# A change to a kernel

A Trainium2 kernel in raw Bass. Each change is traced through the code before it is run; then its result is given, and at the end why.

## The inputs

From the reference program:

~~~python
kernel_name = 'mk_xattn_ffn_d4_seqx_r8_a59b2f'
~~~

The reference program's inputs, by name, type and shape:

~~~text
x: float32 [32, 128, 128]
ctx_1024: float32 [32, 128, 128]
L0_xattn_Wg: float32 [128, 8]
L0_xattn_bg: float32 [8]
L0_xattn_W1: float32 [8, 128, 512]
L0_xattn_b1: float32 [8, 512]
L0_xattn_W2: float32 [8, 512, 128]
L0_xattn_b2: float32 [8, 128]
L0_ffn_centroids: float32 [8, 128]
L0_ffn_routing_bias: float32 [8]
L0_ffn_Wfc_r: float32 [8, 512, 128]
L0_ffn_Wproj_r: float32 [8, 128, 512]
L0_ffn_Wfc_sh: float32 [2, 512, 128]
L0_ffn_Wproj_sh: float32 [2, 128, 512]
L1_xattn_Wq: float32 [128, 128]
L1_xattn_bq: float32 [128]
L1_xattn_Wk: float32 [128, 128]
L1_xattn_bk: float32 [128]
L1_xattn_Wv: float32 [128, 128]
L1_xattn_bv: float32 [128]
L1_xattn_Wo: float32 [128, 128]
L1_xattn_bo: float32 [128]
L1_ffn_gate_w: float32 [8, 128]
L1_ffn_fc1_w: float32 [8, 512, 128]
L1_ffn_fc1_b: float32 [8, 1, 512]
L1_ffn_fc2_w: float32 [8, 512, 128]
L1_ffn_fc2_b: float32 [8, 1, 128]
L2_xattn_w_concat: float32 [128, 128]
L2_ffn_weight: float32 [128, 128]
L2_ffn_bias: float32 [128]
L3_xattn_Wq: float32 [16, 128, 8]
L3_xattn_Wk: float32 [16, 128, 8]
L3_xattn_Wv: float32 [16, 128, 8]
L3_xattn_Wo: float32 [128, 128]
L3_ffn_router_w: float32 [32, 128]
L3_ffn_router_bias: float32 [32]
L3_ffn_gate_w: float32 [32, 128, 128]
L3_ffn_up_w: float32 [32, 128, 128]
L3_ffn_down_w: float32 [32, 128, 128]
L3_ffn_sgate_w: float32 [512, 128]
L3_ffn_sup_w: float32 [512, 128]
L3_ffn_sdown_w: float32 [128, 512]
~~~

## The kernel

This version passes the check below. Parts that the changes do not touch are left out, as marked.

~~~python
from contextlib import ExitStack
import numpy as np
import concourse.bass as bass
from concourse import mybir
F32 = mybir.dt.float32
F32R = mybir.dt.float32r
BF16 = mybir.dt.bfloat16
F16 = mybir.dt.float16
FP8 = mybir.dt.float8e4
U32 = mybir.dt.uint32
ALU = mybir.AluOpType
ACT = mybir.ActivationFunctionType
AX = mybir.AxisListType
D = 128
TILES = 32
N = TILES * D
CH = 512
CHUNKS = N // CH
TPC = CH // D
PAIRS = CHUNKS // 2
EPS = 1e-5
EP = 40
# ... lines 23 to 28 stand in the diff
BIG = 1e30
class Counter:
    def __init__(self, sem, base, per, slots):
        self.sem, self.base, self.per, self.slots = sem, base, per, slots
        self.credit = per * slots
    def done(self, i):
        return i * self.per + (self.base + self.per * (1 + self.slots))
    def free(self, i):
        return i * self.per + (self.base + self.per)
class Chain:
    def __init__(self, sem):
        self.sem, self.count = sem, 0
# ... lines 41 to 44 left out
class Core:
    def __init__(self, nc, ctx):
        self.nc, self.ctx, self.counters, self.chains = nc, ctx, {}, {}
        self.passed = ctx.enter_context(nc.semaphore("s_passed"))
    def sb(self, name, shape, dt=F32, ctx=None):
        return (ctx or self.ctx).enter_context(self.nc.sbuf_tensor(name, shape, dt))
    def ps(self, name, ctx, shape=(128, CH), dt=F32):
        return ctx.enter_context(self.nc.psum_tensor(name, list(shape), dt))
    def counter(self, name, items, per=1, slots=2):
        if name not in self.counters:
            self.counters[name] = [self.ctx.enter_context(self.nc.semaphore(f"s_{name}")), 0]
        sem, base = self.counters[name]
        self.counters[name][1] += (items + slots) * per
        return Counter(sem, base, per, slots)
# ... lines 59 to 62 left out
def cols(i, n=CH):
    return bass.ds(i * n, n)
def mm3(pe, out, ah, al, bh, bl, start=True, stop=True):
    pe.matmul(out, ah, bh, start=start, stop=False)
    pe.matmul(out, ah, bl, start=False, stop=False)
    return pe.matmul(out, al, bh, start=False, stop=stop)
def spread(ap, n):
    return ap.unsqueeze(2).to_broadcast([ap.shape[0], ap.shape[1], n])
class Weights:
    def __init__(self, k, name, kind, w_dram, ctx):
        self.columns = 3 * D if kind == "swiglu" else 8 * D
# ... lines 74 to 87 left out
        there, high, both = self.fetched[0], self.first_high, self.first_split
# ... lines 89 to 95 left out
def make_select(k, pool):
# ... lines 97 to 99 left out
    for part in range(3):
        made(pool, pool.affine_select(out=sel, in_=sel, compare_op=ALU.not_equal, fill=1.0,
                                      base=-EP * part, pattern=[[-1, MAXE], [0, D]], channel_multiplier=1))
def setup_phase(k, x, ctxT, router_w, router_b, logits):
    nc = k.nc
    with ExitStack() as here:
        stage = k.sb("ctx_stage", [128, 2, CH], F32, here)
# ... lines 107 to 109 left out
        loaded = k.counter("loaded", 4, 16)
# ... lines 111 to 118 left out
        def _(sp):
            sp.nop().then_inc(loaded.sem, loaded.credit)
            for a in arrived:
                sp.nop().then_inc(a.sem, a.credit)
            sp.dma_start(wr[:], router_w).then_inc(loaded.sem, 16)
            sp.dma_start(br[:], router_b.partition_broadcast(128)).then_inc(loaded.sem, 16)
            with sp.Fori(0, PAIRS) as it:
                for u in range(2):
                    c = it * 2 + u
                    sp.wait_ge(low.sem, low.free(c))
                    sp.sem_inc(k.passed, 1)
                    sp.wait_ge(scored.sem, scored.free(c))
                    sp.sem_inc(k.passed, 1)
                    sp.dma_start(stage[:, u], ctxT[:, cols(c)]).then_inc(arrived[u].sem, 16)
            sp.dma_start(k.X[:, :N // 2], x[:, :N // 2]).then_inc(loaded.sem, 16)
            sp.dma_start(k.X[:, N // 2:], x[:, N // 2:]).then_inc(loaded.sem, 16)
            sp.wait_ge(loaded.sem, loaded.done(3))
# ... lines 136 to 142 left out
        def _(dve):
            for s in (high, low, kept):
                dve.nop().then_inc(s.sem, s.credit)
            dve.wait_ge(loaded.sem, loaded.done(1))
            with dve.Fori(0, PAIRS) as it:
                for u in range(2):
                    c = it * 2 + u
                    dve.wait_ge(arrived[u].sem, arrived[u].done(it))
                    hi, lo = (k.context[:, cols(c, TPC), part, :] for part in range(2))
                    tok = stage[:, u].rearrange("p (t q) -> p t q", q=D)
                    dve.tensor_copy(hi, tok).then_inc(high.sem, 1)
                    dve.wait_ge(high.sem, high.done(c))
                    dve.tensor_tensor(lo, tok, hi.bitcast(F32), ALU.subtract).then_inc(low.sem, 1)
                    dve.wait_ge(scored.sem, scored.done(c))
                    dve.tensor_tensor(
                        logits[:, cols(c, TPC * 8)].rearrange("p (t e) -> p t e", e=8),
                        ps[u][:, :TPC * 8].rearrange("p (t e) -> p t e", e=8),
                        br[:].unsqueeze(1).to_broadcast([128, TPC, 8]), ALU.add).then_inc(kept.sem, 1)
        @block.tensor
        def _(pe):
            pe.nop().then_inc(scored.sem, scored.credit)
            pe.wait_ge(loaded.sem, loaded.done(1))
            with pe.Fori(0, PAIRS) as it:
                for u in range(2):
# ... lines 167 to 169 left out
                    for t in range(TPC):
# ... lines 171 to 173 left out
def norm_phase(k, name, add_y=False, add_xn=False, router=None, quant=None, new_select=False,
               weights=None):
    nc = k.nc
    with ExitStack() as here:
        ystage = k.sb(f"{name}_ystage", [128, 2, CH], F32, here)
        bst = k.sb(f"{name}_bst", [128, 2, TPC, 6], F32, here)
        agg = k.sb(f"{name}_agg", [128, 2, TPC, 2], F32, here)
# ... lines 181 to 184 left out
        xn = k.sb(f"{name}_xn", [128, 4, TPC, D], F32, here)
        xs = k.sb(f"{name}_xs", [128, 2, CH], F32, here)
# ... lines 187 to 198 left out
        normed = k.counter("normed", CHUNKS, slots=4)
        turned = k.counter("turned", CHUNKS, slots=4)
# ... lines 201 to 206 left out
        xn_added = k.counter("xn_added", CHUNKS, slots=4) if add_xn else None
# ... lines 208 to 210 left out
        if router:
# ... lines 212 to 214 left out
            n_loads = 1 if br_dram is None else 2
        if quant:
# ... lines 217 to 222 left out
            x8 = k.sb(f"{name}_x8", [128, 2, CH], FP8, here)
            x16 = k.sb(f"{name}_x16", [128, 2, CH], F16, here)
            o16 = k.sb(f"{name}_o16", [128, 2, CH], F16, here)
        loaded = k.counter("loaded", n_loads, 16) if n_loads else None
# ... lines 227 to 231 left out
        if n_loads:
            @block.sync
            def _(sp):
                sp.nop().then_inc(loaded.sem, loaded.credit)
                if router:
                    sp.dma_start(wr[:], wr_dram).then_inc(loaded.sem, 16)
                    if br_dram is not None:
                        sp.dma_start(br[:], br_dram.partition_broadcast(128)).then_inc(loaded.sem, 16)
                if quant:
                    sp.dma_start(wf[:], w_dram).then_inc(loaded.sem, 16)
                    sp.dma_start(bq[:], b_dram).then_inc(loaded.sem, 16)
                sp.wait_ge(loaded.sem, loaded.done(n_loads - 1))
        @block.scalar
        def _(act):
# ... lines 246 to 248 left out
            if add_y:
                with act.Fori(0, PAIRS) as it:
                    for u in range(2):
                        c = it * 2 + u
                        act.wait_ge(returned.sem, returned.free(c))
                        act.sem_inc(k.passed, 1)
                        act.activation(ystage[:, u], k.Y[:, cols(c)], ACT.Copy).then_inc(staged.sem, 1)
            act.wait_ge(var_eps.sem, var_eps.done(0))
            act.activation(std[:], var[:], ACT.Sqrt).then_inc(rooted.sem, 1)
            with act.Fori(0, PAIRS) as it:
                for u in range(2):
# ... lines 260 to 265 left out
                    if not quant:
                        act.sem_inc(k.passed, 1)
                        act.activation(k.xn[:, 0, cols(c)], psb[u][:], ACT.Copy).then_inc(high.sem, 1)
# ... lines 269 to 275 left out
        def _(pe):
# ... lines 277 to 287 left out
            if n_loads:
                pe.wait_ge(loaded.sem, loaded.done(n_loads - 1))
# ... lines 290 to 331 left out
        def _(dve):
# ... lines 333 to 335 left out
            if n_loads:
                dve.wait_ge(loaded.sem, loaded.done(n_loads - 1))
# ... lines 338 to 344 left out
            with dve.Fori(0, PAIRS) as it:
                chunks = [(u, it * 2 + u) for u in range(2)]
                if add_y:
                    for u, c in chunks:
                        dve.wait_ge(returned.sem, returned.done(c))
                        dve.tensor_tensor(k.X[:, cols(c)], k.X[:, cols(c)], psa[u][:], ALU.add).then_inc(added.sem, 1)
                for u, c in chunks:
# ... lines 352 to 354 left out
                    dve.sem_inc(k.passed, 1)
# ... lines 356 to 358 left out
                for u, c in chunks:
                    dve.wait_ge(stats.sem, stats.done(c))
                    dve.wait_ge(kept_mv.sem, kept_mv.free(c))
                    dve.sem_inc(k.passed, 1)
# ... lines 363 to 386 left out
            def split(i, w):
                chunks = [(u, i * 4 + (2 * w + u)) for u in range(2)]
                for u, c in chunks:
                    dve.wait_ge(taken.sem, taken.done(c))
                    if quant:
                        dve.sem_inc(k.passed, 1)
# ... lines 393 to 395 left out
                        dve.sem_inc(k.passed, 1)
# ... lines 397 to 401 left out
                if quant:
                    for u, c in chunks:
                        dve.wait_ge(rounded.sem, rounded.done(c))
                        dve.tensor_scalar(k.Y[:, cols(c)], o16[:, u], bq[:], None, ALU.add).then_inc(kept.sem, 1)
                if router:
                    for u, c in chunks:
                        dve.wait_ge(scored.sem, scored.done(c))
                        out = logits[:, cols(c, TPC * E)]
                        if br_dram is None:
                            dve.tensor_copy(out, psl[u][:, :TPC * E]).then_inc(kept.sem, 1)
# ... lines 412 to 424 left out
def finish_phase(k, out):
    nc = k.nc
    with ExitStack() as here:
# ... lines 428 to 435 left out
        def _(act):
            act.nop().then_inc(staged.sem, staged.credit)
            with act.Fori(0, PAIRS) as it:
                for u in range(2):
                    c = it * 2 + u
                    act.wait_ge(returned.sem, returned.free(c))
                    act.sem_inc(k.passed, 1)
                    act.activation(ystage[:, u], k.Y[:, cols(c)], ACT.Copy).then_inc(staged.sem, 1)
# ... lines 444 to 455 left out
        def _(dve):
            dve.nop().then_inc(added.sem, added.credit)
            with dve.Fori(0, PAIRS) as it:
                for u in range(2):
                    c = it * 2 + u
                    dve.wait_ge(returned.sem, returned.done(c))
                    dve.tensor_tensor(k.X[:, cols(c)], k.X[:, cols(c)], psa[u][:], ALU.add).then_inc(added.sem, 1)
        @block.sync
        def _(sp):
            sp.nop().then_inc(stored.sem, stored.credit)
            with sp.Fori(0, PAIRS) as it:
                for u in range(2):
                    c = it * 2 + u
                    sp.wait_ge(added.sem, added.done(c))
                    sp.sem_inc(k.passed, 1)
                    sp.dma_start(out[:, cols(c)], k.X[:, cols(c)]).then_inc(stored.sem, 16)
            sp.wait_ge(stored.sem, stored.done(CHUNKS - 1))
def route_phase(k, name, E, top, logits, rule, shared=0, bias=None, cap=None, weights=None):
    nc = k.nc
    W = TILES * E
    with ExitStack() as here:
# ... lines 477 to 486 left out
        loaded = k.counter("loaded", 1, 16) if bias is not None else None
# ... lines 488 to 495 left out
        ready = k.counter("rev_ready", 1)
# ... lines 497 to 509 left out
        def _(sp):
            if bias is not None:
                sp.nop().then_inc(loaded.sem, loaded.credit)
                sp.dma_start(br[:], bias.partition_broadcast(128)).then_inc(loaded.sem, 16)
                sp.wait_ge(loaded.sem, loaded.done(0))
# ... lines 515 to 517 left out
        def _(pool):
            pool.nop().then_inc(ready.sem, ready.credit)
# ... lines 520 to 529 left out
            pool.nop().then_inc(ready.sem, 1)
# ... lines 531 to 545 left out
        def _(pe):
            for s in (pturned, counted):
                pe.nop().then_inc(s.sem, s.credit)
            if cap is not None:
                pe.wait_ge(ready.sem, ready.done(0))
# ... lines 551 to 554 left out
            flat = parts[:].rearrange("p t s e -> p (t s e)")
# ... lines 556 to 564 left out
        def _(dve):
            for s in (shifted, split, pkept, masks_ready):
                dve.nop().then_inc(s.sem, s.credit)
            if bias is not None:
                dve.wait_ge(loaded.sem, loaded.done(0))
# ... lines 570 to 585 left out
            dve.wait_ge(ready.sem, ready.done(0))
# ... lines 587 to 609 left out
            if cap is not None:
# ... lines 611 to 614 left out
                src, dst, s = total[0], total[1], E
                while s < top * W:
                    link(dve, dve.tensor_copy(dst[:, :s], src[:, :s]))
                    link(dve, dve.tensor_tensor(dst[:, s:], src[:, s:], src[:, :top * W - s], ALU.add))
                    src, dst, s = dst, src, 2 * s
# ... lines 620 to 630 left out
            with dve.Fori(0, PAIRS) as it:
                for u in range(2):
                    c = it * 2 + u
                    dve.wait_ge(pturned.sem, pturned.done(c))
                    dve.tensor_copy(k.combT[:, cols(c)], psc[u][:3 * EP, :]).then_inc(pkept.sem, 1)
# ... lines 636 to 638 left out
def moe_phase(k, name, E, kind, weights, b1_dram=None, b2_dram=None):
# ... lines 640 to 644 left out
    Q = WC // 4
    HB = CH if glu else 2 * CH
# ... lines 647 to 649 left out
    half = E // 2
    steps = E * CHUNKS
    with ExitStack() as here:
# ... lines 653 to 665 left out
        loaded = k.counter("loaded", 2 if b1_dram is not None else 0, 16)
        arrived = [k.counter(f"arrived{v}", half, 16) for v in range(2)]
        whigh = k.counter("w_high", 4 * E, slots=8)
        wsplit = k.counter("w_split", 4 * E, slots=8)
# ... lines 670 to 674 left out
        second = k.counter("second_product", steps, slots=RH)
# ... lines 676 to 681 left out
        def sweep(eng, step):
            with eng.Fori(0, half - 1) as i:
                for j in range(STEPS):
                    step(i, j, False)
            for j in range(STEPS):
                step(half - 1, j, True)
# ... lines 688 to 692 left out
        def _(sp):
            sp.nop().then_inc(loaded.sem, loaded.credit)
            for a in arrived:
                sp.nop().then_inc(a.sem, a.credit)
            if b1_dram is not None:
                sp.dma_start(b1[:], b1_dram).then_inc(loaded.sem, 16)
                sp.dma_start(b2[:], b2_dram).then_inc(loaded.sem, 16)
# ... lines 700 to 702 left out
            with sp.Fori(0, half - 1) as i:
                for v in range(2):
                    sp.wait_ge(wsplit.sem, wsplit.free(i * 8 + (4 * v + 11)))
                    sp.sem_inc(k.passed, 1)
                    sp.dma_start(raw[:, v], w_dram[:, bass.ds(i * (2 * WC) + (v + 2) * WC, WC)]) \
                        .then_inc(arrived[v].sem, 16)
        @block.gpsimd
        def _(pool):
            for s in (whigh, wsplit, summed):
                pool.nop().then_inc(s.sem, s.credit)
            def split(i, v, q):
                n = i * 8 + (4 * v + q)
                part = slice(q * Q, q * Q + Q)
                pool.tensor_scalar(wh[:, v % 2, part], raw[:, v % 2, part], 1.0, None, ALU.mult) \
                    .then_inc(whigh.sem, 1)
                pool.wait_ge(whigh.sem, whigh.done(n))
                pool.tensor_tensor(wl[:, v % 2, part], raw[:, v % 2, part],
                                              wh[:, v % 2, part].bitcast(F32), ALU.subtract).then_inc(wsplit.sem, 1)
# ... lines 721 to 725 left out
            def step(i, j, last):
                c, v = j % CHUNKS, j // CHUNKS
                if 1 <= c <= 4 and not (last and v == 1):
                    if c == 1:
# ... lines 730 to 734 left out
                        pool.sem_inc(k.passed, 1)
# ... lines 736 to 739 left out
                pool.tensor_tensor(k.Y[:, c * CH:c * CH + CH], k.Y[:, c * CH:c * CH + CH], yt[:, j % 2],
# ... lines 741 to 743 left out
        def _(pe):
            for s in (first, second, bcast):
                pe.nop().then_inc(s.sem, s.credit)
            def up(i, j):
                c, v = j % CHUNKS, (j // CHUNKS) % 2
                t = i * STEPS + j
                xh, xl = (k.xn[:, part, c * CH:c * CH + CH] for part in range(2))
                if c == 0:
                    pe.wait_ge(wsplit.sem, wsplit.done(i * 8 + (4 * (j // CHUNKS) + 3)))
                for p in range(PER):
# ... lines 754 to 758 left out
                    for f in range(2):
                        w = slice((2 * p + f) * D, (2 * p + f) * D + D)
                        last = mm3(pe, bank[:, f * CH:f * CH + CH], wh[:, v, w], wl[:, v, w], xh, xl)
                    last.then_inc(first.sem, 1)
            def down(i, j):
# ... lines 764 to 766 left out
                pe.matmul(psc[j % 2][:], k.select[:3 * EP, bass.ds(i * (2 * D) + v * D, D)],
                                    k.combT[:, c * CH:c * CH + CH], start=True, stop=True).then_inc(bcast.sem, 1)
                pe.wait_ge(weighed.sem, weighed.free(t))
                for p in range(PER):
                    pe.wait_ge(hsplit.sem, hsplit.done(i * (PER * STEPS) + (PER * j + p)))
                    for f in range(2 if PER == 2 else 1):
                        n = 2 * p + f
                        w = slice(W1 + n * D, W1 + n * D + D)
                        h = slice(n * CH, n * CH + CH)
                        last = mm3(pe, psy[j % 2][:], wh[:, v, w], wl[:, v, w], hh[:, j % RH, h], hl[:, j % RH, h],
# ... lines 777 to 788 left out
        def _(act):
            for s in (shared, gated) + ((hhigh,) if glu else (hidden,)):
                act.nop().then_inc(s.sem, s.credit)
            if b1_dram is not None:
                act.wait_ge(loaded.sem, loaded.done(1))
            def front(i, j):
                t = i * STEPS + j
                if glu:
                    act.wait_ge(first.sem, first.done(t))
                    act.wait_ge(hidden.sem, hidden.free(t))
                    act.activation(gate[:, j % 2], psu[j % 2][:, :CH], func).then_inc(gated.sem, 1)
                    return
                for p in range(PER):
# ... lines 802 to 804 left out
                    act.sem_inc(k.passed, 1)
                    for f in range(2):
                        b = b1[:, bass.ds(i * (2 * FT) + (j // CHUNKS) * FT + 2 * p + f, 1)] if b1_dram is not None \
                            else 0.0
                        last = act.activation(hf[:, p, f * CH:f * CH + CH], psu[p][:, f * CH:f * CH + CH], func, bias=b)
# ... lines 810 to 834 left out
        def _(dve):
# ... lines 836 to 838 left out
            if b1_dram is not None:
                dve.wait_ge(loaded.sem, loaded.done(1))
            def front(i, j):
                t = i * STEPS + j
                if glu:
                    dve.wait_ge(gated.sem, gated.done(t))
                    dve.wait_ge(hsplit.sem, hsplit.free(t))
                    dve.tensor_tensor(hf[:, j % 2], gate[:, j % 2], psu[j % 2][:, CH:], ALU.mult) \
                        .then_inc(hidden.sem, 1)
                    return
                for p in range(PER):
                    n = i * (PER * STEPS) + (PER * j + p)
                    part = slice(p * HB, p * HB + HB)
                    dve.wait_ge(hidden.sem, hidden.done(n))
                    dve.wait_ge(second.sem, second.free(t))
                    dve.tensor_copy(hh[:, j % RH, part], hf[:, p]).then_inc(hhigh.sem, 1)
                    dve.wait_ge(hhigh.sem, hhigh.done(n))
                    dve.tensor_tensor(hl[:, j % RH, part], hf[:, p], hh[:, j % RH, part].bitcast(F32),
# ... lines 857 to 862 left out
            def weigh(i, j):
# ... lines 864 to 867 left out
                if b1_dram is not None:
                    dve.scalar_tensor_tensor(yt[:, j % 2], psy[j % 2][:],
                                                         b2[:, bass.ds(i * 2 + j // CHUNKS, 1)], share[:, j % 2],
# ... lines 871 to 886 left out
def attention_phase(k, name, kind, w_q=None, w_k=None, w_v=None, w_o=None, b_q=None, b_k=None, b_v=None, b_o=None,
                    ctx_tok=None):
    nc = k.nc
    stable = kind == "stablemax"
    project = w_q is not None
    scale = float(np.float32(1.0) / np.float32(np.sqrt(np.float32(HD))))
    BPC = TPC
# ... lines 894 to 902 stand in the diff
        vtmp = k.sb(f"{name}_vtmp", [128, CH], F32, here)
        rot = k.sb(f"{name}_rot", [128, 2, CH], F32, here)
        rs = k.sb(f"{name}_rs", [128, 2, HEADS], F32, here)
        ost = k.sb(f"{name}_ost", [128, 2, D], F32, here)
        ot = k.sb(f"{name}_ot", [128, 2, D], F32, here)
        wo = k.sb(f"{name}_wo", [D, D], F32, here)
        prob = k.Y[:].rearrange("p (s g c) -> p s g c", s=2, g=GROUPS)
        expd = k.scratch[:].rearrange("p (g c) -> p g c", g=GROUPS)
        if project:
# ... lines 912 to 914 left out
        if stable:
            ptmp = k.scratch[:, 2 * CH:3 * CH]
            bias = k.sb(f"{name}_bias", [128, 3], F32, here)
            bo = k.scratch[:, 3 * CH:3 * CH + D]
        else:
            mx = k.sb(f"{name}_mx", [128, 2, 4], F32, here)
        pss = [k.ps(f"{name}_pss{g}", here) for g in range(NB)]
        pst = [] if stable else [k.ps(f"{name}_pst{g}", here) for g in range(2)]
        pso = [k.ps(f"{name}_pso{u}", here) for u in range(2)]
        psm = k.ps(f"{name}_psm", here)
# ... lines 925 to 936 stand in the diff
        tmp_high = k.counter("piece_high", 2 * CHUNKS * project, slots=1)
        mov_ready = k.counter("mov_ready", CHUNKS * project, slots=1)
        stat_ready = k.counter("stat_ready", CHUNKS * project)
        v_taken = k.counter("v_taken", CHUNKS * (not project), slots=1)
        score = k.counter("score", GROUPS * TILES, slots=32)
        curve = k.counter("curve", GROUPS * TILES)
        shift = k.counter("shift", GROUPS * TILES)
        exped = k.counter("exped", GROUPS * TILES)
        tposed = k.counter("tposed", GROUPS * TILES * (not stable), slots=4)
        probs = k.counter("probs", GROUPS * TILES, slots=NB)
        values = k.counter("values", TILES, slots=8)
        padded = k.counter("padded", 2 * TILES, slots=16)
        octets = k.counter("octets", TILES, slots=1)
# ... lines 950 to 956 left out
        xadded = k.counter("xadded", TILES, slots=1)
        bo_added = k.counter("bo_added", int(stable))
        block = here.enter_context(nc.Block())
        def sweep(eng, chunk_piece, scores, item, after_first=None):
            for q in range(4):
                chunk_piece(0, 0, q)
            for g in range(GROUPS):
# ... lines 964 to 966 left out
            def body(i, last):
                for j in range(BODY):
                    if not (last and j >= BPC):
                        chunk_piece(i, 1 + j // BPC, j % BPC)
                    item(i, j, not (last and j == BODY - 1))
            with eng.Fori(0, CHUNKS // 2 - 1) as i:
                body(i, False)
            body(CHUNKS // 2 - 1, True)
        def chunk(i, u):
# ... lines 976 to 986 stand in the diff
                    sp.dma_start(wraw[:, n * D:n * D + D], w).then_inc(loaded.sem, 16)
            if stable:
                for n, b in enumerate((b_q, b_k, b_v)):
# ... lines 990 to 996 stand in the diff
                    c = chunk(i, u)
# ... lines 998 to 1025 stand in the diff
            pool.nop().then_inc(bo_added.sem, bo_added.credit)
            pool.nop().then_inc(padded.sem, padded.credit)
# ... lines 1028 to 1035 stand in the diff
                                                k.X[:].rearrange("p (t d) -> p t d", d=D),
                                                bo.unsqueeze(1).to_broadcast([128, TILES, D]), ALU.add) \
                                                    .then_inc(bo_added.sem, 1)
            with pool.Fori(0, CHUNKS // 2) as i:
                for j in range(BODY):
                    u, b = j // BPC, j % BPC
                    if b == 0:
                        if project:
# ... lines 1044 to 1046 left out
                    for o in range(2):
                        if o == 0:
                            pool.wait_ge(octets.sem, octets.free(i * BODY + j))
                        else:
                            pool.wait_ge(values.sem, values.free(i * BODY + (j + 7)))
                        pool.sem_inc(k.passed, 1)
                        pool.tensor_copy(vpad[:, o, :, 0:HD],
                                                    vx[:, u, b, o * OCT * HD:(o + 1) * OCT * HD]
                                                    .rearrange("p (h d) -> p h d", h=OCT)).then_inc(padded.sem, 1)
        order = (0, 1) if stable else (1, 0)
        @block.tensor
        def _(pe):
# ... lines 1059 to 1065 stand in the diff
            def chunk_piece(i, u, q):
                if not project:
                    return
                c = chunk(i, u)
                n = i * 8 + (4 * u + q)
                pe.wait_ge(piece_out.sem, piece_out.free(n))
                if q == 3:
                    pe.wait_ge(piece_out.sem, piece_out.done(i * 8 + (4 * u + 2)))
                    for t in range(TPC):
# ... lines 1075 to 1078 left out
                w = slice(w * D, w * D + D)
                if q < 2 and order[q] == 0:
                    xh, xl = (k.xn[:, part, cols(c)] for part in range(2))
                else:
                    xh, xl = (k.context[:, cols(c, TPC), part, :] for part in range(2))
                mm3(pe, psm[:], wh[:, w], wl[:, w], xh, xl).then_inc(pieces.sem, 1)
# ... lines 1085 to 1099 stand in the diff
                pe.wait_ge(probs.sem, probs.free(n))
                for h in range(4):
                    last = pe.transpose(pst[g % 2][:, D * h:D * h + D], expd[:, g, D * h:D * h + D], k.ident[:])
                last.then_inc(tposed.sem, 1)
            def times_v(i, j, g):
                n = batch(i, j)
                if g % 2 == 0:
                    pe.wait_ge(padded.sem, padded.done(i * (2 * BODY) + (2 * j + g // 2)))
# ... lines 1108 to 1117 left out
                if g == GROUPS - 1:
# ... lines 1119 to 1132 left out
            def item(i, j, more):
                for g in range(GROUPS):
# ... lines 1135 to 1146 left out
                times_v(i, j, GROUPS - 1)
                if j == BODY - 1:
# ... lines 1149 to 1153 left out
        def _(act):
            for s in (exped, rawtaken, otaken) + ((curve,) if stable else (probs,)):
                act.nop().then_inc(s.sem, s.credit)
            if stable:
                nc.scalar.preload_act_table_set("natural_log_exp_and_others")
                act.wait_ge(loaded.sem, loaded.done(n_loads - 1))
            def chunk_piece(i, u, q):
                if q != 2 or not project:
# ... lines 1162 to 1169 left out
            def scores(i, j, g):
                n = group(i, j, g)
                act.wait_ge(shift.sem, shift.done(n))
                if stable:
                    act.wait_ge(probs.sem, probs.free(i * (BODY * GROUPS) + (j * GROUPS + g + 2)))
# ... lines 1175 to 1188 left out
            def item(i, j, more):
                for g in range(GROUPS):
                    if g == 0 and j > 0:
                        take_raw(i, j - 1)
                    if not stable:
                        act.wait_ge(tposed.sem, tposed.done(group(i, j, g)))
                        act.wait_ge(values.sem, values.free(i * BODY + (j + 6)))
# ... lines 1196 to 1200 left out
                if j == BODY - 1:
                    take_raw(i, j)
                    take(i, j)
            sweep(act, chunk_piece, scores, item)
        @block.vector
        def _(dve):
            for s in (wh_done, wl_done, piece_out, tmp_high, mov_ready, stat_ready, v_taken, shift, inverse,
# ... lines 1208 to 1215 stand in the diff
                dve.wait_ge(wh_done.sem, wh_done.done(0))
                dve.tensor_tensor(wl[:], wraw, wh[:].bitcast(F32), ALU.subtract).then_inc(wl_done.sem, 1)
                dve.wait_ge(wl_done.sem, wl_done.done(0))
            def chunk_piece(i, u, q):
                c = chunk(i, u)
                n = i * 8 + (4 * u + q)
                if q == 2:
                    return
                if q == 3:
                    dve.wait_ge(padded.sem, padded.free(i * (4 * BPC) + (2 * u * BPC + 7)))
                    if project:
                        dve.wait_ge(pieces.sem, pieces.done(n))
                        src = psm[:]
                    else:
                        dve.wait_ge(v_in.sem, v_in.done(c))
                        src = vtmp[:]
                    ins = dve.tensor_copy(vx[:, u % 2], src.rearrange("p (b d) -> p b d", b=BPC))
                    ins.then_inc((piece_out if project else v_taken).sem, 1)
                    return
                if not project:
# ... lines 1236 to 1248 stand in the diff
                        dve.wait_ge(stat_ready.sem, stat_ready.free(i * 2 + (u + 1)))
                    else:
                        dve.wait_ge(mov_ready.sem, mov_ready.done(c))
                    dve.tensor_scalar(ptmp, psm[:], bias[:, q:q + 1], scale if q == 0 else 1.0,
# ... lines 1253 to 1259 stand in the diff
                dve.tensor_tensor(lo, src, hi.bitcast(F32), ALU.subtract).then_inc(ready.sem, 1)
                if not stable:
                    dve.wait_ge(ready.sem, ready.done(c))
                    dve.nop().then_inc(piece_out.sem, 1)
            def front(i, j, g):
                n = group(i, j, g)
                dve.wait_ge(score.sem, score.done(n))
                if stable:
                    dve.wait_ge(curve.sem, curve.free(n))
                    dve.tensor_scalar(rot[:, g % 2], pss[g][:], -1.0, 0.0, ALU.mult, ALU.max).then_inc(shift.sem, 1)
                    return
                s3 = pss[g % 2][:].rearrange("p (h q) -> p h q", h=4)
# ... lines 1272 to 1277 left out
            def back(i, j, g):
                dve.wait_ge(exped.sem, exped.done(group(i, j, g)))
                dve.wait_ge(values.sem, values.free(i * BODY + (j + 6)))
                dve.scalar_tensor_tensor(prob[:, j % 2, g], pss[g][:], 0.0, expd[:, g % 2],
                                                   ALU.max, ALU.add).then_inc(probs.sem, 1)
            def scores(i, j, g):
# ... lines 1284 to 1286 left out
                elif stable and j > 0:
                    back(i, j - 1, GROUPS - 1)
            def normalise(i, j):
# ... lines 1290 to 1293 left out
                dve.reciprocal(rs[:, j % 2], o[:, :, HD]).then_inc(inverse.sem, 1)
                dve.wait_ge(inverse.sem, inverse.done(n))
                dve.wait_ge(oturned.sem, oturned.free(n))
                dve.tensor_tensor(ost[:, j % 2].rearrange("p (h d) -> p h d", d=HD), o[:, :, :HD],
                                            spread(rs[:, j % 2], HD), ALU.mult).then_inc(onorm.sem, 1)
            def add(i, j):
                n = batch(i, j)
                dve.wait_ge(oproj.sem, oproj.done(n))
                dve.tensor_tensor(k.X[:, cols(n, D)], k.X[:, cols(n, D)], psr[:, D:2 * D], ALU.add) \
                    .then_inc(xadded.sem, 1)
            def item(i, j, more):
                if stable and not more:
                    back(i, j, GROUPS - 1)
                for g in range(GROUPS):
# ... lines 1308 to 1313 left out
                if j == BODY - 1:
# ... lines 1315 to 1320 left out
def network(nc, a, out):
    with ExitStack() as ctx:
        k = Core(nc, ctx)
        k.X = k.sb("X", [128, N])
        k.Y = k.sb("Y", [128, N])
        k.xn = k.sb("xn", [128, 2, N], F32R)
        k.context = k.sb("context", [128, TILES, 2, D], F32R)
        k.scratch = k.sb("scratch", [128, N // 2])
        k.combT = k.scratch[:].bitcast(BF16)[:3 * EP, :]
# ... lines 1330 to 1335 stand in the diff
        route_phase(k, "r0", 8, 2, logits(8), "logits")
        with ExitStack() as here:
            w = Weights(k, "m0", "relu", a["L0x_w"], here)
            norm_phase(k, "n0", new_select=True, weights=w)
            moe_phase(k, "m0", 8, "relu", w, a["L0x_b1"], a["L0x_b2"])
        norm_phase(k, "n1", add_y=True, add_xn=True, router=(a["L0f_cT"], None, 8, logits(8)))
# ... lines 1342 to 1348 left out
        with ExitStack() as here:
            w = Weights(k, "m3", "relu", a["L1f_w"], here)
            route_phase(k, "r3", 8, 2, logits(8), "softmax", cap=2 * N // 8, weights=w)
# ... lines 1352 to 1363 left out
def _lay_out(v):
    v = {n: np.asarray(a) for n, a in v.items()}
    def tokens(x):
        return x.reshape(TILES, D, D).transpose(1, 0, 2).reshape(D, N)
# ... lines 1368 to 1387 left out
    laid = {
        "x": tokens(v["x"]), "ctxT": v["ctx_1024"].reshape(N, D).T, "ctx_tok": tokens(v["ctx_1024"]),
# ... lines 1390 to 1405 left out
def kernel(**inputs):
# ... lines 1407 to 1410 left out
    aps = {n[3:]: nc.dram_tensor(n, a.shape, mybir.dt.from_np(a.dtype), kind="ExternalInput").ap()
           for n, a in arrays.items()}
    out = nc.dram_tensor("out_x", (D, N), F32, kind="ExternalOutput").ap()
# ... lines 1414 to 1417 left out
~~~

## The check

Each version is built for the chip and then run in the instruction-level simulator with its race detector on. The run must end, and the outputs must be finite and agree with the reference within bounds. A version can fail by a data race, a semaphore race, a deadlock, NaN or inf, wrong values, a read of memory that it has not written, or a refusal by the build. The simulator fills memory that was never written with NaN and refuses most reads of bytes that still belong to an earlier tile.

## Change 1, to the kernel above

~~~diff
--- before.py
+++ after.py
@@ -23,6 +23,7 @@
 MAXE = 36
 HEADS = 16
 HD = D // HEADS
+PIECES = 3
 GROUPS = HEADS // 4
 OCT = 8
 HR = D // OCT
@@ -894,9 +895,10 @@
     BODY = 2 * BPC
     NB = GROUPS if stable else 2
     with ExitStack() as here:
-        stat = k.sb(f"{name}_stat", [128, 2, 2, CH], F32R, here)
-        mov = k.sb(f"{name}_mov", [128, BPC, 2, D], F32R, here) if project else None
-        ring = k.sb(f"{name}_ring", [128, 2, 2, 2, HEADS, D], F32R, here)
+        flat = k.sb(f"{name}_flat", [128, 2, CH], F32R, here) if project else None
+        mov = k.sb(f"{name}_mov", [128, 2, CH], F32R, here) if project else None
+        stat = k.sb(f"{name}_stat", [128, 2, GROUPS, CH], F32R, here)
+        ring = k.sb(f"{name}_ring", [128, 2, GROUPS, 4, 2 * D], F32R, here)
         vx = k.sb(f"{name}_vx", [128, 2, BPC, HEADS * HD], F32, here)
         vpad = k.select[:].bitcast(F32).rearrange("p (o h w) -> p o h w", o=2, h=OCT)
         oraw = k.sb(f"{name}_oraw", [128, 2, 2 * D], F32, here)
@@ -925,12 +927,14 @@
         psr = k.ps(f"{name}_psr", here)
         n_loads = (5 if stable else 1) + (3 if project else 0)
         loaded = k.counter("loaded", n_loads, 16)
-        masked = [k.counter(f"masked{s}", CHUNKS, 16 * HEADS, slots=1) for s in range(2)]
-        stat_in = [k.counter(f"stat_in{u}", CHUNKS // 2 * (not project), 16, slots=1) for u in range(2)]
+        masked = [k.counter(f"masked{s}", CHUNKS, 16 * 4 * PIECES, slots=1) for s in range(2)]
+        stat_in = [k.counter(f"stat_in{u}", CHUNKS // 2, 16 * PIECES, slots=1) for u in range(2)]
+        mov_out = k.counter("mov_out", CHUNKS, 16 * (1 if project else 2), slots=1)
+        stat_out = k.counter("stat_out", CHUNKS, 16, slots=1)
         v_in = k.counter("v_in", CHUNKS * (not project), 16, slots=1)
         wh_done = k.counter("proj_w_high", int(project))
         wl_done = k.counter("proj_w_low", int(project))
-        zeroed = k.counter("zeroed", 3)
+        zeroed = k.counter("zeroed", 4)
         half_zeroed = k.counter("half_zeroed", 1)
         pieces = k.counter("piece_product", 4 * CHUNKS * project, slots=1)
         piece_out = k.counter("piece_taken", 4 * CHUNKS * project, slots=1)
@@ -976,11 +980,14 @@
             return i * 2 + u
         def batch(i, j):
             return i * BODY + j
+        mov_rows, stat_rows = k.mov_rows, k.stat_rows
+        by_head = mov_rows.rearrange("(g r i) c -> r i g c", r=4, i=HD)
+        by_group = stat_rows.rearrange("(g x) c -> x g c", x=4 * HD)
         def group(i, j, g):
             return i * (BODY * GROUPS) + (j * GROUPS + g)
         @block.sync
         def _(sp):
-            for s in [loaded, v_in] + stat_in + masked:
+            for s in [loaded, v_in, mov_out, stat_out] + stat_in + masked:
                 sp.nop().then_inc(s.sem, s.credit)
             if project:
                 for n, w in enumerate((w_q, w_k, w_v)):
@@ -990,7 +997,7 @@
                     sp.dma_start(bias[:, n:n + 1], b).then_inc(loaded.sem, 16)
                 sp.dma_start(bo, b_o.partition_broadcast(128)).then_inc(loaded.sem, 16)
             sp.dma_start(wo[:], w_o).then_inc(loaded.sem, 16)
-            sp.wait_ge(zeroed.sem, zeroed.done(2))
+            sp.wait_ge(zeroed.sem, zeroed.done(3))
             sp.wait_ge(half_zeroed.sem, half_zeroed.done(0))
             with sp.Fori(0, CHUNKS // 2) as i:
                 for u in range(2):
@@ -998,28 +1005,41 @@
                     if project:
                         sp.wait_ge(mov_ready.sem, mov_ready.done(c))
                         sp.sem_inc(k.passed, 1)
-                        src = mov
+                        sp.dma_start(mov_rows[:, cols(c, 2 * CH)], mov[:].rearrange("p s q -> p (s q)").bitcast(F32)) \
+                            .then_inc(mov_out.sem, 16)
+                        sp.wait_ge(stat_ready.sem, stat_ready.done(c))
+                        sp.sem_inc(k.passed, 1)
+                        sp.dma_start(stat_rows[:, cols(c, 2 * CH)], flat[:].rearrange("p s q -> p (s q)").bitcast(F32)) \
+                            .then_inc(stat_out.sem, 16)
                     else:
-                        sp.wait_ge(score.sem, score.free(i * (2 * GROUPS * BPC) + (u * GROUPS * BPC + 15)))
-                        sp.sem_inc(k.passed, 1)
-                        sp.dma_start(stat[:, u].bitcast(F32), k.xn[:, :, cols(c)].bitcast(F32)) \
-                            .then_inc(stat_in[u].sem, 16)
+                        for part in range(2):
+                            sp.dma_start(mov_rows[:, bass.ds(c * (2 * CH) + part * CH, CH)]
+                                         .rearrange("p (t q) -> p t q", q=D),
+                                         k.context[:, cols(c, TPC), part, :].bitcast(F32)).then_inc(mov_out.sem, 16)
+                        sp.dma_start(stat_rows[:, cols(c, 2 * CH)].rearrange("p (s q) -> p s q", s=2),
+                                     k.xn[:, :, cols(c)].bitcast(F32)).then_inc(stat_out.sem, 16)
                         sp.wait_ge(v_taken.sem, v_taken.free(c))
                         sp.sem_inc(k.passed, 1)
                         sp.dma_start(vtmp[:], ctx_tok[:, cols(c)]).then_inc(v_in.sem, 16)
-                        src = None
+                    sp.wait_ge(mov_out.sem, mov_out.done(c))
                     for half in range(2):
                         sp.wait_ge(score.sem, score.free(i * (4 * 8) + ((2 * u + half) * 8 + 23)))
                         sp.sem_inc(k.passed, 1)
-                        for h in range(HEADS):
-                            rows = slice(h * HD, h * HD + HD)
-                            if src is None:
-                                rows_in = k.context[rows, bass.ds(c * BPC + 2 * half, 2), :, :]
-                            else:
-                                rows_in = mov[rows, 2 * half:2 * half + 2, :, :]
-                            sp.dma_start(ring[rows, half, :, :, h, :].rearrange("p b s q -> p (b s) q").bitcast(F32),
-                                         rows_in.rearrange("p b s q -> p (b s) q").bitcast(F32)
-                                         ).then_inc(masked[half].sem, 16)
+                        for piece, part in enumerate((0, 1, 0)):
+                            for h in range(4):
+                                row = 4 * HD * piece + HD * h
+                                tok = bass.ds(c * (2 * CH) + part * CH + 2 * D * half, 2 * D)
+                                sp.dma_start(ring[row:row + HD, half, :, h, :].bitcast(F32),
+                                             by_head[h][:, :, tok]).then_inc(masked[half].sem, 16)
+                        if half == 0:
+                            sp.wait_ge(stat_out.sem, stat_out.done(c))
+                            sp.wait_ge(score.sem, score.free(i * (2 * GROUPS * BPC) + (u * GROUPS * BPC + 15)))
+                            sp.sem_inc(k.passed, 1)
+                            for piece, part in enumerate((0, 0, 1)):
+                                row = 4 * HD * piece
+                                sp.dma_start(stat[row:row + 4 * HD, u].bitcast(F32),
+                                             by_group[:, :, bass.ds(c * (2 * CH) + part * CH, CH)]) \
+                                    .then_inc(stat_in[u].sem, 16)
         @block.gpsimd
         def _(pool):
             pool.nop().then_inc(zeroed.sem, zeroed.credit)
@@ -1028,8 +1048,10 @@
             pool.memset(vpad.rearrange("p o h w -> p (o h w)"), 0.0).then_inc(zeroed.sem, 1)
             pool.wait_ge(zeroed.sem, zeroed.done(0))
             pool.memset(vpad[:, :, :, HD:HD + 1], 1.0).then_inc(zeroed.sem, 1)
-            pool.memset(ring[:, 0].rearrange("p b l h q -> p (b l h q)").bitcast(F32), 0.0).then_inc(zeroed.sem, 1)
-            pool.wait_ge(zeroed.sem, zeroed.done(2))
+            pool.memset(ring[:, 0].rearrange("p g h q -> p (g h q)").bitcast(F32), 0.0).then_inc(zeroed.sem, 1)
+            pool.memset(stat[4 * HD * PIECES:].rearrange("p s g q -> p (s g q)").bitcast(F32), 0.0) \
+                .then_inc(zeroed.sem, 1)
+            pool.wait_ge(zeroed.sem, zeroed.done(3))
             if stable:
                 pool.wait_ge(loaded.sem, loaded.done(n_loads - 1))
                 pool.tensor_tensor(k.X[:].rearrange("p (t d) -> p t d", d=D),
@@ -1059,7 +1081,7 @@
             for s in (pieces, score, tposed, octets, values, rawturned, oturned, oproj):
                 pe.nop().then_inc(s.sem, s.credit)
             pe.wait_ge(loaded.sem, loaded.done(n_loads - 1))
-            pe.wait_ge(zeroed.sem, zeroed.done(2))
+            pe.wait_ge(zeroed.sem, zeroed.done(3))
             pe.wait_ge(half_zeroed.sem, half_zeroed.done(0))
             if project:
                 pe.wait_ge(wl_done.sem, wl_done.done(0))
@@ -1085,15 +1107,12 @@
             def scores(i, j, g):
                 u, b, half = (j // BPC) % 2, j % BPC, (j // 2) % 2
                 if g == 0:
-                    if project:
-                        pe.wait_ge(stat_ready.sem, stat_ready.done(i * 2 + j // BPC))
-                    else:
-                        pe.wait_ge(stat_in[u].sem, stat_in[u].done(i + j // BODY))
+                    pe.wait_ge(stat_in[u].sem, stat_in[u].done(i + j // BODY))
                     pe.wait_ge(masked[half].sem, masked[half].done(i * 2 + j // BPC))
                 pe.wait_ge((probs if stable else shift).sem, (probs if stable else shift).free(group(i, j, g)))
                 a = slice(b * D, b * D + D)
-                m = ring[:, half, b % 2, :, 4 * g:4 * g + 4, :].rearrange("p l h q -> p l (h q)")
-                mm3(pe, pss[g % NB][:], stat[:, u, 0, a], stat[:, u, 1, a], m[:, 0], m[:, 1]).then_inc(score.sem, 1)
+                pe.matmul(pss[g % NB][:], stat[:, u, g, a], ring[:, half, g, :, D * (b % 2):D * (b % 2) + D],
+                                    start=True, stop=True).then_inc(score.sem, 1)
             def tpose(i, j, g):
                 n = group(i, j, g)
                 pe.wait_ge(exped.sem, exped.done(n))
@@ -1208,8 +1227,7 @@
                       onorm, xadded) + ((probs,) if stable else (curve,)):
                 dve.nop().then_inc(s.sem, s.credit)
             dve.nop().then_inc(half_zeroed.sem, half_zeroed.credit)
-            dve.memset(ring[:, 1].rearrange("p b l h q -> p (b l h q)").bitcast(F32), 0.0) \
-                .then_inc(half_zeroed.sem, 1)
+            dve.memset(ring[:, 1].rearrange("p g h q -> p (g h q)").bitcast(F32), 0.0).then_inc(half_zeroed.sem, 1)
             dve.wait_ge(loaded.sem, loaded.done(n_loads - 1))
             if project:
                 dve.tensor_copy(wh[:], wraw).then_inc(wh_done.sem, 1)
@@ -1236,13 +1254,11 @@
                     return
                 dve.wait_ge(pieces.sem, pieces.done(n))
                 if q == 0:
-                    for m in masked:
-                        dve.wait_ge(m.sem, m.free(c))
-                    hi, lo, ready = mov[:, :, 0, :], mov[:, :, 1, :], mov_ready
+                    dve.wait_ge(mov_out.sem, mov_out.free(c))
+                    hi, lo, ready = mov[:, 0], mov[:, 1], mov_ready
                 else:
-                    dve.wait_ge(score.sem, score.free(i * (2 * GROUPS * BPC) + (u * GROUPS * BPC + 15)))
-                    hi, lo = (stat[:, u % 2, part].rearrange("p (t q) -> p t q", q=D) for part in range(2))
-                    ready = stat_ready
+                    dve.wait_ge(stat_out.sem, stat_out.free(c))
+                    hi, lo, ready = flat[:, 0], flat[:, 1], stat_ready
                 src = psm[:]
                 if stable:
                     if q == 0:
@@ -1253,7 +1269,6 @@
                                                     ALU.add, ALU.mult).then_inc(piece_out.sem, 1)
                     dve.wait_ge(piece_out.sem, piece_out.done(n))
                     src = ptmp
-                src = src.rearrange("p (t q) -> p t q", q=D)
                 m = i * 4 + (2 * u + q)
                 dve.tensor_copy(hi, src).then_inc(tmp_high.sem, 1)
                 dve.wait_ge(tmp_high.sem, tmp_high.done(m))
@@ -1330,6 +1345,8 @@
         k.select = k.sb("select", [128, MAXE * D], BF16)
         k.ident = k.sb("ident", [D, D])
         k.identb = k.sb("identb", [D, D], BF16)
+        k.mov_rows, k.stat_rows = (nc.dram_tensor(f"{s}_rows", (128, 2 * N), F32, kind="Internal").ap()
+                                   for s in ("mov", "stat"))
         def logits(E):
             return k.scratch[:, :TILES * E]
         setup_phase(k, a["x"], a["ctxT"], a["L0x_Wg"], a["L0x_bg"], logits(8))
~~~

### Trace

1. Hunks in order.
- `PIECES = 3` is added.
- SBUF: new `flat` [128,2,CH]; `mov` becomes [128,2,CH]; `stat` becomes [128,2,GROUPS,CH]; `ring` becomes [128,2,GROUPS,4,2*D].
- Counters: `masked` gets per 16*4*PIECES, `stat_in` per 16*PIECES; `mov_out` and `stat_out` are new; `zeroed` has 4 items.
- Views `by_head` and `by_group` are made on the DRAM tensors.
- SP credits `mov_out` and `stat_out`, and waits `zeroed.done(3)`.
- SP loop: it stores to `mov_rows`/`stat_rows`, then gathers into `ring` and `stat` rows by piece.
- Pool: a new memset of `stat[4 * HD * PIECES:]`, then a wait on `zeroed.done(3)`.
- PE waits `zeroed.done(3)`; `scores` always waits `stat_in` and issues one matmul in place of `mm3`.
- DVE: the `ring[:, 1]` memset is reshaped; the waits on `masked` and `score` become `mov_out.free(c)` and `stat_out.free(c)`; targets are `mov` and `flat`; the `src` rearrange is removed.
- `network`: Internal DRAM `mov_rows` and `stat_rows`, (128, 2N).

2. Constants. HD = 8, GROUPS = 4, BPC = 4, BODY = 8, 4*HD = 32, 4*HD*PIECES = 96. There are 16 score increments per chunk, 128 in all.

3. Space per partition. Before: `stat` 2*2*512*4 = 8192, `mov` 4*2*128*4 = 4096, `ring` 2*2*2*16*128*4 = 65536, total 77824. After: `flat` 4096, `mov` 4096, `stat` 2*4*512*4 = 16384, `ring` 2*4*4*256*4 = 32768, total 57344. The phase shrinks by 20 KiB. Two semaphores are added, against the 256 on the core in the Trainium skill, "Trainium Kernel Development and Optimization", of which some are reserved; the full count cannot be formed from the printed lines, and counters are shared by name.

4. Shapes of the gathers. `by_head` is [r=4, i=8, g=4, c]; DRAM row = 32g + 8r + i, which is head 4g + r. `ring[row:row + HD, half, :, h, :]` is [8,4,256], and `by_head[h][:, :, tok]` is [8,4,256]. `stat[row:row + 32, u]` is [32,4,512], and `by_group[:, :, ds(.., CH)]` is [32,4,512]. Partitions come from dim 0 on the SBUF side; the group step is on the DRAM side. Last chunk: c = 7, part 1, half 1 gives 7168 + 512 + 256 + 256 = 8192, the end of the row exactly.

5. Is the product the same? Ring rows 32*piece + 8h + i carry parts (hi, lo, hi) in column block h only. Stat rows 32*piece + x carry (hi, hi, lo). The contraction gives stat_hi·mov_hi + stat_hi·mov_lo + stat_lo·mov_hi, the three terms of `mm3`. Off-block ring entries are zero, so head h meets only stat rows 8h..8h+7 of each piece. Tokens: tile b uses `half = (j // 2) % 2` and offset `D * (b % 2)`, so token 256*half + 128*(b%2) = 128b, matching `a = slice(b * D, ...)`. The output is [128, (h q)] = 512 columns, one bank, `start=True`. The moving operand is [128,4,128] with steps inside the row.

6. Never-written rows. The matmul reads all 128 partitions. `ring` is zeroed whole, half 0 by Pool and half 1 by DVE. `stat` rows 0..95 come from DMA; rows 96..127, both slots, come from the new memset, which starts at partition 96 and covers one quadrant. No NaN meets a zero.

7. `zeroed`. Credit 2, then four increments of 1; `done(3)` = base + 3 + 3 = base + 6 = credit plus all four memsets. The next base advances (4+2)*1 = 6, which agrees. SP and PE wait for the final value, so the order of the memsets does not matter.

8. DMA counter totals. `masked`: 12 DMAs × 16 = 192 = per; 8 items; `done(0)` = base + 384 = credit plus 192. `stat_in`: 3 × 16 = 48 = per; 4 trips per slot; the item count lost `* (not project)`, as both paths now issue. `mov_out`: one DMA with project (16), two without (32). `stat_out`: one DMA in both paths. All agree with the bases.

9. Two DMAs in flight on one semaphore? The Trainium skill, "DMA: Bandwidth & Descriptors", warns that a later DMA can fill the count. `mov_out` chunk c+1 is issued after `sp.wait_ge(mov_out.sem, mov_out.done(c))`, and `stat_out` c+1 after `stat_out.done(c)`. `stat_in[u]` trip i+1 follows the score wait of step 11, which lies after PE's `stat_in[u].done(i)`. `masked[half]` follows step 10. DVE's `mov_out.free(c)` = base + 16(c+1) is credit plus c stores; store c needs `mov_ready.done(c)`, which follows that wait. At c = 0 the wait is met by the credit alone, posted before any store.

10. Ring overwrite. `score.free(x)` with slots 32 needs x + 1 − 32 scores done. With x = 16c + 8*half + 23 that is 16c + 8*half − 8. For c = 1, half 0: 8 scores, tiles 0 and 1 of chunk 0. For c = 1, half 1: 16. For c = 7, half 1: 112, all of chunk 6. Each covers the last reader of that half.

11. Stat overwrite. x = 32i + 16u + 15 needs 16(c−1) scores, all of chunk c−2, the last reader of slot u. For c = 0, 1 the credit suffices; for c = 7 it is 96. This wait moved from DVE to SP along with the write.

12. DRAM ordering. The page of step 9 says a DMA reading what another wrote must wait on its completion. Ring gathers follow `mov_out.done(c)`; stat gathers follow `stat_out.done(c)`. Chunks use disjoint columns within a phase. Across phases, every gather has been waited on by PE through `masked` and `stat_in` for its tile, so no read is left open at the phase's end.

13. `mov` and `flat` reuse. DVE writes chunk c after store c−1 has landed (`mov_out.free(c)`, `stat_out.free(c)`). The removed `masked.free(c)` waits guarded gathers out of `mov`, which no longer exist. SP reads `mov` after `mov_ready.done(c)`, which is raised by the `lo` subtract, itself behind `tmp_high.done(m)`. `hi`, `lo` and `src` are all [128,512] without the rearrange. Without project, the stores read `k.xn` and `k.context`, which no printed line of this phase writes.

14. Deadlock with project. The prologue runs pieces 0..3 of chunk 0 on PE before `scores`, so `mov_ready(0)` and `stat_ready(0)` arrive. SP then issues half 0, stat, half 1 with no score needed. In the loop, the pieces of chunk c+1 run at q = j % 4 during chunk c. SP waits `mov_ready(c+1)` (first item), `stat_ready(c+1)` (second item), then 16c + 8 scores. Do those 8 scores need SP? They need `masked[0].done(c)` and `stat_in` of chunk c, issued earlier. DVE's piece q = 1 waits `stat_out.free(c+1)`, also issued in SP's previous trip. Half 0 and stat of c+1 go out once 16c + 8 scores are done; half 1 needs 16c + 16, which needs only `masked[1].done(c)`. PE's first score of chunk c+1 needs half 0 and stat only. At j = 8, `u = 0` and `stat_in[0].done(i + 1)` and `masked[0].done(2i + 2)` name the right items. Lines 1135 to 1146, which place the look-ahead `scores`, are left out; tile 4c+4 does not precede tile 4c+1 in any printed index. No cycle appears.

15. Weighing. Counts, shapes, zero fill and arithmetic close. The riskiest new access is the gather from `stat_rows` into `stat[.., u]`: its read is closed by `sp.wait_ge(stat_out.sem, stat_out.done(c))` and its write by the `score.free(... + 15)` wait. The build accepting the partition-96 memset and the dynamic DRAM offsets is the remaining uncertainty. The version should pass.

Verdict before the run: it passes the check (chance of passing: 77 in 100).

### Result

The version failed with a data race.

~~~text
RaceCondition: Serialization hazard (Pool instruction with Q7 core 6 writing SBUF partitions 96-111 then Pool instruction with Q7 core 0 writing SBUF partitions 96-111): the earlier instruction is Pool instruction #319 and engine Pool is only synchronized with Pool instructions through #317 when the current instruction issues; two Q7 cores both reading, or both writing, the same 16 SBUF partitions at the same time can corrupt data and hang the Pool engine (seen on trn2 hardware). Make the Pool engine wait for the earlier instruction's completion before it issues the current one.
Earlier instruction:
I-7289 :  PL Memset out=[dt.float32@a1_ring_set:[[8192, 128], [1, 4096]]] mode=Const constant=0  update:S[s_zeroed]++1
Current instruction:
I-7290 :  PL Memset out=[dt.float32@a1_stat_set+393216:[[4096, 32], [1, 4096]]] mode=Const constant=0  update:S[s_zeroed]++1
~~~

## Trying a fix

Pool writes one 16-partition group from two Q7 cores. The ring memset, I-7289 (#319), starts at partition 0, so core 6 serves 96-111. The new `stat[4 * HD * PIECES:]` memset, I-7290, starts at 96, and cores count from an operand's start partition: core 0 serves 96-111. The tiles differ, but the partitions collide. Pool's only preceding `zeroed` wait, `done(0)`, covers the first vpad memset; `done(3)` comes after I-7290. Step 7 treated memset order as immaterial to SP and PE, overlooking Pool itself. The repair needs #319's completion before I-7290 issues. With credit 2, `zeroed.done(2)` is base + 5, exactly three memsets. Waiting there keeps the zero fill; `done(3)` already protects subsequent Pool work. No other printed Pool line has this partition-offset slip.

~~~diff
--- before.py
+++ after.py
@@ -1050,4 +1050,5 @@
             pool.memset(vpad[:, :, :, HD:HD + 1], 1.0).then_inc(zeroed.sem, 1)
             pool.memset(ring[:, 0].rearrange("p g h q -> p (g h q)").bitcast(F32), 0.0).then_inc(zeroed.sem, 1)
+            pool.wait_ge(zeroed.sem, zeroed.done(2))
             pool.memset(stat[4 * HD * PIECES:].rearrange("p s g q -> p (s g q)").bitcast(F32), 0.0) \
                 .then_inc(zeroed.sem, 1)
~~~

Pool issues the stat memset only after all three earlier memsets have completed, so cores 6 and 0 no longer overlap. The wait needs only increments already issued by Pool, and the fourth increment is ordered after it; no count or space changes. The run stopped during this phase's setup, so a race in the DRAM gathers or a fault in the left-out look-ahead could still appear. The traced counts make passing more likely than not. Chance of passing: 83 in 100.

The patched version passed the check.

The run confirms that the wait removes the race and that no further fault stops this check; the patched version was not run on a chip. The patch cures the fault: the `stat` memset now issues only after the three earlier Pool memsets have completed. It gives up only the overlap of that memset with them and keeps the whole change. The printed Pool lines show no other place to mend.

## Why change 1 failed

The deciding rule comes from the message: two Q7 cores must not both read, or both write, the same 16 SBUF partitions at the same time; here both write, in different tensors. The Trainium skill, "GPSIMD Engine Reference", says consecutive Pool instructions are no barrier between cores. Before the change, the unwaited `ring` and `vpad` memsets were both unsliced in partitions, so each core kept its own. The message reports corruption and hangs on trn2; no chip run is shown.

The trace in hindsight. Step 7 went wrong: "SP and PE wait for the final value, so the order of the memsets does not matter." Its count, base + 6, is right, but it covers only the consumers. The new memset was never compared with its neighbour on Pool.

Step 6 had the deciding fact, "starts at partition 96 and covers one quadrant", and used it only to rule out NaN. Step 15 named "the partition-96 memset" as a risk of build refusal, not of ordering, so its "The version should pass" was wrong too.

A different start partition on back-to-back Pool instructions, with the skill's warning that they overlap across cores, called for that question; the patched version answers it with one wait. The `score.free` counts of steps 10 and 11 recount correctly, and so do the space sums of step 3 for a phase with `project`.

To carry over. When two Pool compute instructions both read, or both write, the same 16 SBUF partitions through operands that start at different partitions, check that Pool waits for the earlier one's completion before it issues the later one, even if the tensors differ and other Pool instructions stand between them.
